# A change to a kernel

A Trainium2 kernel in raw Bass. Each change is traced through the code before it is run; then its result is given, and at the end why.

## The inputs

The reference program's inputs, by name, type and shape:

~~~text
x: float32 [4, 512, 256]
ctx_1024: float32 [4, 512, 256]
mask_1x1xSxS2_ik0: int32 [1, 1, 512, 512]
L0_xattn_Wq: float32 [256, 256]
L0_xattn_bq: float32 [256]
L0_xattn_Wk: float32 [256, 256]
L0_xattn_bk: float32 [256]
L0_xattn_Wv: float32 [256, 256]
L0_xattn_bv: float32 [256]
L0_xattn_Er: float32 [512, 16]
L0_ffn_router_w: float32 [8, 256]
L0_ffn_w1: float32 [8, 1024, 256]
L0_ffn_b1: float32 [8, 1024]
L0_ffn_w2: float32 [8, 256, 1024]
L0_ffn_b2: float32 [8, 256]
L1_xattn_w_q: float32 [256, 256]
L1_xattn_w_k: float32 [256, 256]
L1_xattn_w_v: float32 [256, 256]
L1_xattn_w_o: float32 [256, 256]
L1_ffn_w_gate: float32 [1024, 256]
L1_ffn_w_up: float32 [1024, 256]
L1_ffn_w_down: float32 [256, 1024]
~~~

## The kernel

This version passes the check below. Parts that the changes do not touch are left out, as marked.

~~~python
from contextlib import ExitStack
import concourse.bass as bass
from concourse import mybir
ALU = mybir.AluOpType
ACT = mybir.ActivationFunctionType
AX = mybir.AxisListType
F32 = mybir.dt.float32
BF16 = mybir.dt.bfloat16
I32 = mybir.dt.int32
U32 = mybir.dt.uint32
P = 128
B, S, D = 4, 512, 256
TOK = B * S
TT = TOK // P
DK = D // P
HEADS, DH = 16, 16
NBH = B * HEADS
# ... lines 18 to 23 stand in the diff
PIECES = 6
KP = PIECES * DH
RING = 4
GROUP = 4
ROUND = 2 * GROUP
VW = DH + 1
CG = 32
# ... lines 31 to 33 left out
def wait(eng, sem, value):
    if isinstance(value, int) and value <= 0:
        return
    eng.wait_ge(sem, value)
def build(nc, a, out):
    top = ExitStack()
    def dram(name, shape, dt):
# ... lines 41 to 46 stand in the diff
            return nc.alloc_semaphore(name)
        def sb(ctx, name, shape, dt=F32):
            return ctx.enter_context(nc.sbuf_tensor(name, shape, dt))
        def banks(ctx, name, n, dt=F32):
            return [ctx.enter_context(nc.psum_tensor(f"{name}{i}", [P, 512], dt)) for i in range(n)]
        x = sb(top, "x", [P, TT, D])
        xn = sb(top, "xn", [P, TT, D])
        xnT = sb(top, "xnT", [P, DK, TOK])
# ... lines 55 to 60 stand in the diff
                mv = sb(ctx, f"mv{tag}", [P, TT, 2])
                ve = sb(ctx, f"ve{tag}", [P, TT])
                sd = sb(ctx, f"sd{tag}", [P, TT])
                rs = sb(ctx, f"rs{tag}", [P, TT])
                t1 = sb(ctx, f"t1{tag}", [P, TT])
                t2 = sb(ctx, f"t2{tag}", [P, TT])
                ps = banks(ctx, f"lnps{tag}", 4)
                s_stat, s_var, s_sd, s_rs = (sem(f"s_{n}{tag}") for n in ("stat", "var", "sd", "rs"))
                s_xn, s_tr, s_ev = (sem(f"s_{n}{tag}") for n in ("xn", "tr", "ev"))
                block = ctx.enter_context(nc.Block())
                @block.vector
                def _(dve):
# ... lines 73 to 81 left out
                    nc.vector.tensor_scalar(ve[:, :], mv[:, :, 1], LN_EPS, None, ALU.add).then_inc(s_var, 1)
                    dve.wait_ge(s_sd, 1)
                    nc.vector.reciprocal(rs[:, :], sd[:, :]).then_inc(s_rs, 1)
                    dve.wait_ge(s_rs, 1)
                    nc.vector.tensor_tensor(t1[:, :], rs[:, :], rs[:, :], ALU.mult).then_inc(s_rs, 1)
# ... lines 87 to 97 left out
                def _(act):
                    act.wait_ge(s_var, 2)
                    nc.scalar.activation(sd[:, :], ve[:, :], ACT.Sqrt).then_inc(s_sd, 1)
                    for u in range(B * DK):
                        c, dk = divmod(u, DK)
                        act.wait_ge(s_tr, u + 1)
                        nc.scalar.copy(xnT[:, dk, c * S:(c + 1) * S], ps[u % 4][:, :]).then_inc(s_ev, 1)
                @block.tensor
                def _(pe):
                    if load_x:
                        pe.wait_ge(s_const, 32)
                    for u in range(B * DK):
                        c, dk = divmod(u, DK)
                        pe.wait_ge(s_xn, NI * (c + 1))
                        wait(pe, s_ev, u - 3)
                        for j in range(NI):
                            tr = nc.tensor.transpose(ps[u % 4][:, j * P:(j + 1) * P],
                                                     xn[:, c * NI + j, dk * P:(dk + 1) * P], ident[:, :])
                        tr.then_inc(s_tr, 1)
        def project(tag, w_q, w_k, w_v, b_q, b_k, b_v, V, ctxT):
            with ExitStack() as ctx:
# ... lines 119 to 126 left out
                s_w, s_mm, s_full, s_r1, s_p2, s_p3 = (sem(f"s_{n}{tag}") for n in ("w", "mm", "full", "r1", "p2", "p3"))
# ... lines 128 to 170 left out
                def _(act):
                    act.wait_ge(s_w, 16 * loads)
                    for g, (qk, c, eh) in enumerate(units):
                        act.wait_ge(s_mm, g + 1)
                        wait(act, s_p3, g - 1)
                        if g >= 2:
                            act.wait_ge(s_out[g % 2], STORES * (g // 2))
                        if b_q is not None:
                            bias = bqk[:, qk, eh:eh + 1]
                            nc.scalar.activation(full[:, g % 2, :], ps[g % 4][:, :], ACT.Identity, bias=bias)
                            nc.scalar.activation(pieces[:, g % 2, 0, :], ps[g % 4][:, :], ACT.Identity,
                                                 bias=bias).then_inc(s_full, 1)
                        else:
                            nc.scalar.copy(full[:, g % 2, :], ps[g % 4][:, :])
                            nc.scalar.copy(pieces[:, g % 2, 0, :], ps[g % 4][:, :]).then_inc(s_full, 1)
# ... lines 186 to 412 left out
                def _(pool):
                    pool.wait_ge(vals.s_zero, 3)
                    def step(n, r, it):
                        if r % GROUP == 0 and (h := group_of(n, r, it, 0)):
                            vals.spread_values(pool, *h)
                    run_heads(pool, 0, NBH - 1, step)
# ... lines 419 to 442 left out
        def masked_attention(mask_bias, maskT, identb):
# ... lines 444 to 446 left out
            with ExitStack() as ctx:
# ... lines 448 to 458 left out
                psM = ctx.enter_context(nc.psum_tensor("mpsM", [P, 1024], BF16))
# ... lines 460 to 465 left out
                def _(sp):
                    def step(n, r, it):
                        if h := stage_of(n, r, it, LOAD):
                            m, slot, turn = h
                            wait(sp, s_bmm, NI * (m - RING + 1))
                            load_head(sp, m, qk[slot][0:KP, :], s_qk[slot])
                    run_heads(sp, -LOAD, last, step)
                @block.tensor
                def _(pe):
                    pe.wait_ge(s_one, RING)
                    def step(n, r, it):
# ... lines 477 to 481 left out
                        for i in range(NI):
# ... lines 483 to 494 left out
                            if rows and i == 1:
# ... lines 496 to 498 left out
                                for k in range(NI):
                                    tr = nc.tensor.transpose(psM[KP:KP + 3, k * P:(k + 1) * P], mp[:, slot, k, 0:3], identb[:, :])
# ... lines 501 to 509 left out
                def _(pool):
                    pool.wait_ge(s_one, RING + 1)
                    pool.wait_ge(vals.s_zero, 3)
                    def step(n, r, it):
                        if r % GROUP == 0 and (h := group_of(n, r, it, 0)):
                            vals.spread_values(pool, *h)
                        if h := stage_of(n, r, it, SOFT):
                            m, slot, turn = h
# ... lines 518 to 532 left out
                def _(dve):
# ... lines 534 to 537 left out
                    def step(n, r, it):
                        if h := stage_of(n, r, it, SOFT):
                            m, slot, turn = h
                            wait(dve, s_soft, NI * m)
                            for i in range(NI):
                                dve.wait_ge(s_smm, NI * m + i + 1)
                                dve.sem_inc(s_seen, 1)
                                nc.vector.tensor_tensor_reduce(
                                    out=unused[:, i, :], in0=psS[i % 2][:, :], in1=mask_bias[:, i, :], scale=1.0, scalar=-3.0e38,
                                    op0=ALU.add, op1=ALU.max, accum_out=mx[:, slot, i:i + 1]).then_inc(s_soft, 1)
                        if r % GROUP == 2 and (h := group_of(n, r, it, 2)):
                            vals.divide(dve, *h)
                    run_heads(dve, -LOAD, last, step)
                @block.scalar
                def _(act):
                    def step(n, r, it):
# ... lines 554 to 556 left out
                        if late and r % GROUP == 0:
                            g, par = group_of(n, r, it, 0)
                            wait(act, vals.s_pv, NI * (g - 1))
                        for j in range(NI):
                            if late:
                                m, slot, turn = late
                                act.wait_ge(s_bmm, NI * m + j + 1)
                                nc.scalar.activation(PT[r][:, j, :], psB[j % 2][:, :], ACT.Exp, scale=1.0 / 4).then_inc(s_exp, 1)
                            if rows and j == 2:
                                m, slot, turn = rows
                                act.wait_ge(s_mt, m + 1)
                                nc.scalar.copy(qk[slot][KP:KM, 0:S], psM[KP:KM, 0:S]).then_inc(s_row, 1)
# ... lines 569 to 574 stand in the diff
            attn = xn[:, :, :].rearrange("p t d -> p (t d)").rearrange("p (m i d) -> p m i d", i=NI, d=DH)
            with ExitStack() as c0:
                ErP = sb(c0, "ErP", [KP, S], BF16)
                with ExitStack() as c1:
                    er = sb(c1, "er", [KP, S])
                    ep = sb(c1, "ep", [KP, 2, S])
                    eb = sb(c1, "eb", [KP, 3, S], BF16)
                    above = sb(c1, "above", [P, P])
                    s_er, s_above, s_cc, s_es, s_pick = (sem(f"s_{n}") for n in ("er", "above", "cc", "es", "pick"))
                    block = c1.enter_context(nc.Block())
                    @block.sync
                    def _(sp):
                        sp.dma_start(x[:, :, :], a["x"].rearrange("b (i p) d -> p (b i) d", p=P)).then_inc(s_const, 16)
                        sp.dma_start(ident[:, :], a["ident"]).then_inc(s_const, 16)
                        sp.dma_start(ctxT[:, :, :], a["ctxT"].rearrange("(k p) t -> p k t", p=P)).then_inc(s_ctx, 16)
# ... lines 590 to 595 stand in the diff
                            sp.dma_start(ErP[rows, :], eb[rows, piece, :]).then_inc(s_pick, 16)
# ... lines 597 to 602 stand in the diff
                        dve.wait_ge(s_const, 32)
                        nc.vector.tensor_copy(identb[:, :], ident[:, :]).then_inc(s_cc, 1)
                        dve.wait_ge(s_er, 16)
                        nc.vector.tensor_copy(eb[:, 0, :], er[:, :]).then_inc(s_es, 1)
                        dve.wait_ge(s_es, 1)
                        nc.vector.tensor_tensor(ep[:, 0, :], er[:, :], eb[:, 0, :], ALU.subtract).then_inc(s_es, 1)
# ... lines 609 to 611 left out
                        nc.vector.tensor_tensor(ep[:, 1, :], ep[:, 0, :], eb[:, 1, :], ALU.subtract).then_inc(s_es, 1)
# ... lines 613 to 618 left out
            def add_attention():
                s_res = sem("s_res")
                with nc.Block() as block:
                    @block.vector
                    def _(dve):
                        for b in range(B):
                            to = x[:, b * NI:(b + 1) * NI, :].rearrange("p i (h d) -> p i h d", d=DH)
                            src = attn[:, b * HEADS:(b + 1) * HEADS, :, :].rearrange("p h i d -> p i h d")
                            for i in range(NI):
                                nc.vector.tensor_tensor(to[:, i], to[:, i], src[:, i], ALU.add).then_inc(s_res, 1)
# ... lines 629 to 635 stand in the diff
                mask_bias = sb(c2, "mask_bias", [P, NI, S])
                maskT = sb(c2, "maskT", [P, NI, S], BF16)
                with ExitStack() as c3:
                    mask = sb(c3, "mask", [P, 2, NI, S], I32)
                    s_mask, s_mb = sem("s_mask"), sem("s_mb")
                    block = c3.enter_context(nc.Block())
                    @block.sync
                    def _(sp):
                        for n, name in enumerate(("mask", "maskT")):
                            sp.dma_start(mask[:, n, :, :], a[name].rearrange("a b (i p) s -> p (a b i) s", p=P)).then_inc(s_mask, 16)
                    @block.vector
                    def _(dve):
                        dve.wait_ge(s_mask, 32)
                        for n, to in enumerate((mask_bias, maskT)):
                            nc.vector.tensor_scalar(to[:, :, :], mask[:, n, :, :], 0.0, NEG, ALU.is_equal, ALU.mult).then_inc(s_mb, 1)
                masked_attention(mask_bias, maskT, identb)
            out_projection(nc, a, sem, sb, banks, x, attn, ident)
        layer_norm("d")
        ffn(nc, a, sem, sb, banks, x, xn, ident, out)
def out_projection(nc, a, sem, sb, banks, x, attn, ident):
    with ExitStack() as ctx:
        w = sb(ctx, "wo", [P, DK, D])
        aN = sb(ctx, "aN", [P, TT, D])
        aT = sb(ctx, "aT", [P, DK, TOK])
        pt = banks(ctx, "opt", 4)
        po = banks(ctx, "opo", 4)
        s_w, s_n, s_tr, s_ev, s_mm, s_x = (sem(f"s_op{n}") for n in ("w", "n", "tr", "ev", "mm", "x"))
        block = ctx.enter_context(nc.Block())
        @block.sync
        def _(sp):
            sp.dma_start(w[:, :, :], a["L1_WoT"].rearrange("(k p) e -> p k e", p=P)).then_inc(s_w, 16)
        @block.vector
        def _(dve):
            for t in range(TT):
                b, i = divmod(t, NI)
                nc.vector.tensor_copy(aN[:, t, :].rearrange("p (h d) -> p h d", d=DH),
                                      attn[:, b * HEADS:(b + 1) * HEADS, i, :]).then_inc(s_n, 1)
            for t in range(TT):
                dve.wait_ge(s_mm, t + 1)
                nc.vector.tensor_tensor(x[:, t, :], po[t % 4][:, 0:D], x[:, t, :], ALU.add).then_inc(s_x, 1)
        @block.tensor
        def _(pe):
            pe.wait_ge(s_w, 16)
            for c in range(B):
                for dk in range(DK):
                    u = c * DK + dk
                    pe.wait_ge(s_n, NI * (c + 1))
                    wait(pe, s_ev, u - 3)
                    for j in range(NI):
                        tr = nc.tensor.transpose(pt[u % 4][:, j * P:(j + 1) * P], aN[:, c * NI + j, dk * P:(dk + 1) * P], ident[:, :])
                    tr.then_inc(s_tr, 1)
                pe.wait_ge(s_ev, DK * (c + 1))
                for j in range(NI):
                    t = c * NI + j
                    wait(pe, s_x, t - 3)
                    for dk in range(DK):
                        mm = nc.tensor.matmul(po[t % 4][:, 0:D], aT[:, dk, t * P:(t + 1) * P], w[:, dk, :],
                                              start=(dk == 0), stop=(dk == DK - 1))
                    mm.then_inc(s_mm, 1)
        @block.scalar
        def _(act):
            for u in range(B * DK):
# ... lines 698 to 845 stand in the diff
        ws = sb(ctx, "ws", [P, 3])
        identb = sb(ctx, "identb", [P, P], BF16)
        with ExitStack() as c1:
            w = [sb(c1, f"wf{n}", [P, 2 * F]) for n in range(3)]
            r1 = sb(c1, "wr1", [P, 2 * F])
            r2 = sb(c1, "wr2", [P, 2 * F])
            asum = sb(c1, "asum", [P, 3])
            scale = sb(c1, "wscale", [P, 3])
            ones = sb(c1, "onesPP", [P, P])
            pm = banks(c1, "pm", 1)[0]
            s_w = [sem(f"s_fw{n}") for n in range(3)]
            s_one, s_sum, s_mm, s_sc, s_q = (sem(f"s_f{n}") for n in ("one", "sum", "mm", "sc", "q"))
            block = c1.enter_context(nc.Block())
            @block.sync
            def _(sp):
                for n, name in enumerate(("gateT", "upT", "downT")):
                    free = F if n < 2 else D
                    sp.dma_start(w[n][:, :].rearrange("p (k f) -> p k f", f=free),
                                 a[name].rearrange("(k p) f -> p k f", p=P)).then_inc(s_w[n], 16)
            @block.tensor
            def _(pe):
                pe.wait_ge(s_one, 1)
                pe.wait_ge(s_sum, 3)
                nc.tensor.matmul(pm[:, 0:3], ones[:, :], asum[:, :], start=True, stop=True).then_inc(s_mm, 1)
# ... lines 870 to 895 left out
        ys = sb(ctx, "ys", [P, TT])
# ... lines 897 to 911 left out
        ptx = [ctx.enter_context(nc.psum_tensor(f"ptx{i}", [P, F], BF16)) for i in range(2)]
        py = banks(ctx, "pfy", 2)
        s_a, s_s, s_r, s_xq, s_tr, s_ev = (sem(f"s_g{n}") for n in ("a", "s", "r", "xq", "tr", "ev"))
        s_g, s_u, s_si, s_h, s_ha, s_hs, s_hr, s_hq, s_ht, s_he, s_y, s_o = (
            sem(f"s_h{n}") for n in ("g", "u", "si", "h", "ha", "hs", "hr", "hq", "ht", "he", "y", "o"))
        s_st = [sem(f"s_st{i}") for i in range(2)]
        block = ctx.enter_context(nc.Block())
# ... lines 919 to 970 left out
        def _(sp):
            for t in range(TT):
                sp.wait_ge(s_o, t + 1)
                sp.dma_start(out_v[t], y[t % 2][:, :]).then_inc(s_st[t % 2], 16)
            for i in range(2):
                sp.wait_ge(s_st[i], 16 * TT // 2)
        @block.tensor
        def _(pe):
            for c in range(B):
                pe.wait_ge(s_xq, NI * (c + 1))
                wait(pe, s_ev, c - 1)
                for dk in range(DK):
                    for j in range(NI):
                        tr = nc.tensor.transpose(ptx[c % 2][:, (dk * NI + j) * P:(dk * NI + j + 1) * P],
                                                 xq[:, c * NI + j, dk * P:(dk + 1) * P], identb[:, :])
                tr.then_inc(s_tr, 1)
            def gate_up(t):
# ... lines 988 to 990 left out
                for n in range(2):
                    wait(pe, s_si, 2 * (t - 1) + n + 1)
                    for dk in range(DK):
                        mm = nc.tensor.matmul(pg[n][:, :], xqT[:, dk, t * P:(t + 1) * P], gq[:, dk, n * 512:(n + 1) * 512],
# ... lines 995 to 997 left out
                    for dk in range(DK):
                        mm = nc.tensor.matmul(pu[n][:, :], xqT[:, dk, t * P:(t + 1) * P], uq[:, dk, n * 512:(n + 1) * 512],
# ... lines 1000 to 1002 left out
            for t in range(TT):
# ... lines 1004 to 1008 left out
                for f in range(FB):
                    tr = nc.tensor.transpose(ptx[i][:, f * P:(f + 1) * P], hq[i][:, f * P:(f + 1) * P], identb[:, :])
# ... lines 1011 to 1013 left out
                for f in range(FB):
                    mm = nc.tensor.matmul(py[i][:, 0:D], hqT[i][:, f * P:(f + 1) * P], dq[:, f, :],
                                          start=(f == 0), stop=(f == FB - 1))
                mm.then_inc(s_y, 1)
        @block.scalar
        def _(act):
            for c in range(B):
                act.wait_ge(s_tr, c + 1)
                nc.scalar.copy(xqT[:, :, c * S:(c + 1) * S], ptx[c % 2][:, :].rearrange("p (k s) -> p k s", s=S)).then_inc(s_ev, 1)
            act.wait_ge(s_s, 3)
            def hidden_out(t):
                act.wait_ge(s_ht, t + 1)
                wait(act, s_y, t - 1)
                nc.scalar.copy(hqT[t % 2][:, :], ptx[t % 2][:, :]).then_inc(s_he, 1)
            for t in range(TT):
                wait(act, s_h, 2 * (t - 1))
                for n in range(2):
                    act.wait_ge(s_g, 2 * t + n + 1)
# ... lines 1032 to 1036 left out
def kernel(**inputs):
    import numpy as np
    import concourse.bacc as bacc
    from concourse.bass_utils import run_bass_kernel_spmd
# ... lines 1041 to 1046 stand in the diff
        "mask": g["mask_1x1xSxS2_ik0"], "maskT": t(g["mask_1x1xSxS2_ik0"]),
        "above": np.triu(np.ones((P, P), np.float32), 1),
        "ident": np.eye(P, dtype=np.float32),
        "iota": np.ascontiguousarray(np.broadcast_to(np.arange(E, dtype=np.float32), (P, E))),
        "L0_WqT": t(g["L0_xattn_Wq"]), "L0_WkT": t(g["L0_xattn_Wk"]), "L0_WvT": t(g["L0_xattn_Wv"]),
# ... lines 1052 to 1058 stand in the diff
    }
    nc = bacc.Bacc("TRN2", target_bir_lowering=False, num_devices=1)
    aps = {n: nc.dram_tensor(f"in_{n}", v.shape, mybir.dt.from_np(v.dtype), kind="ExternalInput").ap()
           for n, v in arrays.items()}
    out = nc.dram_tensor("out", (B, S, D), F32, kind="ExternalOutput").ap()
# ... lines 1064 to 1066 left out
~~~

## The check

Each version is built for the chip and then run in the instruction-level simulator with its race detector on. The run must end, and the outputs must be finite and agree with the reference within bounds. A version can fail by a data race, a semaphore race, a deadlock, NaN or inf, wrong values, a read of memory that it has not written, or a refusal by the build. The simulator fills memory that was never written with NaN and refuses most reads of bytes that still belong to an earlier tile. The race detector takes semaphore waits and drains, with what follows from them, as order. Queue order serves between TensorE's matmuls and transposes, except in the row-tile case below; on another engine it does not order a compute instruction's write after an earlier compute instruction's read, whatever the distance. It also counts as data races, when nothing orders them, two engines on one PSUM bank and 32-partition quadrant, reads included; two matmuls from different row tiles of one tiling mode into one bank and quadrant; and two Pool instructions in which different Q7 cores both read or both write the same 16 partitions, the cores being counted from each operand's start partition. A wait on an engine's compute instruction covers its earlier compute instructions. Most reads of SBUF or PSUM bytes last written under another tensor's name are refused, padding included.

## Change 1, to the kernel above

~~~diff
--- before.py
+++ after.py
@@ -18,6 +18,8 @@
 NI = S // P
 E, F, TOPK = 8, 1024, 2
 FB = F // P
+SLOT_TILES = (TOK * TOPK + E * (P - 1)) // P
+W1_ROW = DK * F + FB
 NEG = -2.0 ** 100
 LN_EPS = 1e-5
 MAGIC = 1.5 * 2.0 ** 23
@@ -41,6 +43,8 @@
         return nc.dram_tensor(name, shape, dt)
     packed = dram("packed", (PIECES, B, D, 2, S), BF16)
     REL_W = sum(w for unit in CAUSAL_UNITS for _, _, w in unit)
+    slots_in = dram("slots_in", (SLOT_TILES * P, D), F32)
+    slots_out = dram("slots_out", (SLOT_TILES * P, D), F32)
     rel = [dram(f"rel_{r}", (P, REL_W), F32) for r in range(RING)]
     with top:
         def sem(name):
@@ -55,6 +59,7 @@
         ident = sb(top, "ident", [P, P])
         s_const = sem("s_const")
         s_ctx = sem("s_ctx")
+        s_zeroed = sem("s_zeroed")
         def layer_norm(tag, load_x=False):
             with ExitStack() as ctx:
                 stats = sb(ctx, f"stats{tag}", [P, TT, 6])
@@ -569,6 +574,7 @@
                     run_heads(act, -LOAD, last, step)
         with ExitStack() as ctx:
             ctxT = sb(ctx, "ctxT", [P, DK, TOK])
+            zero_row = sb(ctx, "zero_row", [P, D])
             V = sb(ctx, "V", [P, NBH, NI, VW])
             identb = sb(ctx, "identb0", [P, P], BF16)
             dmask = sb(ctx, "dmask", [P, P], BF16)
@@ -590,6 +596,9 @@
                         er_t = a["ErT"].tensor
                         sp.dma_start(er[:, :], bass.AP(er_t, 0, [[0, PIECES], [S, DH], [1, S]])).then_inc(s_er, 16)
                         sp.dma_start(above[:, :], a["above"]).then_inc(s_above, 16)
+                        sp.wait_ge(s_cc, 1)
+                        sp.dma_start(slots_in[:, :].rearrange("(n p) d -> p n d", p=P),
+                                     zero_row[:, :].unsqueeze(1).broadcast_to([P, SLOT_TILES, D])).then_inc(s_zeroed, 16)
                         sp.wait_ge(s_es, 5)
                         for g, piece in enumerate(LK):
                             rows = slice(g * DH, (g + 1) * DH)
@@ -597,6 +606,7 @@
                         sp.wait_ge(s_pick, 16 * PIECES)
                     @block.vector
                     def _(dve):
+                        nc.vector.memset(zero_row[:, :], 0.0).then_inc(s_cc, 1)
                         nc.vector.memset(V[:, :, :, DH:VW], 1.0).then_inc(s_cc, 1)
                         dve.wait_ge(s_above, 16)
                         nc.vector.tensor_scalar(dmask[:, :], above[:, :], NEG, None, ALU.mult).then_inc(s_cc, 1)
@@ -629,7 +639,7 @@
             with nc.cleanup_on_exit():
                 add_attention()
                 layer_norm("b")
-                moe(nc, a, sem, sb, banks, x, xnT, ident)
+                moe(nc, a, sem, sb, banks, x, xn, xnT, ident, slots_in, slots_out, s_zeroed)
             layer_norm("c")
             project("c", a["L1_WqT"], a["L1_WkT"], a["L1_WvT"], None, None, None, V, ctxT)
             with ExitStack() as c2:
@@ -698,148 +708,300 @@
                 c, dk = divmod(u, DK)
                 act.wait_ge(s_tr, u + 1)
                 nc.scalar.copy(aT[:, dk, c * S:(c + 1) * S], pt[u % 4][:, :]).then_inc(s_ev, 1)
-def moe(nc, a, sem, sb, banks, x, xnT, ident):
+def moe(nc, a, sem, sb, banks, x, xn, xnT, ident, slots_in, slots_out, s_zeroed):
     with ExitStack() as ctx:
-        wtok = sb(ctx, "wtok", [P, TT, E])
-        with ExitStack() as c1:
-            rw = sb(c1, "rw", [P, DK, E])
-            iota = sb(c1, "iota", [P, E])
-            lg = sb(c1, "lg", [P, TT, E])
-            best = sb(c1, "best", [P, TT, 8])
-            bidx = sb(c1, "bidx", [P, TT, 8], U32)
-            idx = sb(c1, "idx", [P, TT, 8])
-            d12 = sb(c1, "d12", [P, TT])
-            e12 = sb(c1, "e12", [P, TT])
-            p1 = sb(c1, "p1", [P, TT])
-            p2 = sb(c1, "p2", [P, TT])
-            den = sb(c1, "den", [P, TT])
-            oh = sb(c1, "oh", [P, 2, TT, E])
-            pl = banks(c1, "pl", 1)[0]
-            s_w, s_mm, s_lg, s_b, s_i, s_d, s_e, s_p, s_oh = (sem(f"s_ro{n}") for n in ("w", "mm", "lg", "b", "i", "d", "e", "p", "oh"))
-            block = c1.enter_context(nc.Block())
-            @block.sync
-            def _(sp):
-                sp.dma_start(rw[:, :, :], a["routerT"].rearrange("(k p) e -> p k e", p=P)).then_inc(s_w, 16)
-                sp.dma_start(iota[:, :], a["iota"]).then_inc(s_w, 16)
-            @block.tensor
-            def _(pe):
-                pe.wait_ge(s_w, 32)
-                for t in range(TT):
-                    for dk in range(DK):
-                        mm = nc.tensor.matmul(pl[:, t * E:(t + 1) * E], xnT[:, dk, t * P:(t + 1) * P], rw[:, dk, :],
-                                              start=(dk == 0), stop=(dk == DK - 1))
-                mm.then_inc(s_mm, 1)
-            @block.scalar
-            def _(act):
-                act.wait_ge(s_d, 1)
-                nc.scalar.activation(e12[:, :], d12[:, :], ACT.Exp).then_inc(s_e, 1)
-            @block.vector
-            def _(dve):
-                dve.wait_ge(s_mm, 1)
-                nc.vector.tensor_copy(lg[:, :, :].rearrange("p t e -> p (t e)"), pl[:, 0:TT * E]).then_inc(s_lg, 1)
-                dve.wait_ge(s_lg, 1)
-                for t in range(TT):
-                    nc.vector.max(best[:, t, :], lg[:, t, :]).then_inc(s_b, 1)
-                for t in range(TT):
-                    dve.wait_ge(s_b, t + 1)
-                    last = nc.vector.max_index(bidx[:, t, :], best[:, t, :], lg[:, t, :])
-                last.then_inc(s_i, 1)
-                nc.vector.tensor_tensor(d12[:, :], best[:, :, 1], best[:, :, 0], ALU.subtract).then_inc(s_d, 1)
-                dve.wait_ge(s_i, 1)
-                nc.vector.tensor_copy(idx[:, :, :], bidx[:, :, :]).then_inc(s_i, 1)
-                dve.wait_ge(s_e, 1)
-                nc.vector.tensor_scalar(den[:, :], e12[:, :], 1.0, None, ALU.add).then_inc(s_p, 1)
-                dve.wait_ge(s_p, 1)
-                nc.vector.reciprocal(p1[:, :], den[:, :]).then_inc(s_p, 1)
-                dve.wait_ge(s_p, 2)
-                nc.vector.tensor_tensor(p2[:, :], e12[:, :], p1[:, :], ALU.mult).then_inc(s_p, 1)
-                dve.wait_ge(s_i, 2)
-                dve.wait_ge(s_w, 32)
-                for n in range(2):
-                    nc.vector.tensor_tensor(oh[:, n, :, :], iota[:, :].unsqueeze(1).broadcast_to([P, TT, E]),
-                                            idx[:, :, n:n + 1].broadcast_to([P, TT, E]), ALU.is_equal).then_inc(s_oh, 1)
-                dve.wait_ge(s_p, 3)
-                for n, p in enumerate((p1, p2)):
-                    dve.wait_ge(s_oh, n + 1)
-                    nc.vector.tensor_tensor(oh[:, n, :, :], oh[:, n, :, :], p[:, :].unsqueeze(2).broadcast_to([P, TT, E]),
-                                            ALU.mult).then_inc(s_oh, 1)
-                dve.wait_ge(s_oh, 4)
-                nc.vector.tensor_tensor(wtok[:, :, :], oh[:, 0, :, :], oh[:, 1, :, :], ALU.add).then_inc(s_oh, 1)
-        w1 = [sb(ctx, f"w1_{i}", [P, DK, F]) for i in range(2)]
-        w2 = [sb(ctx, f"w2_{i}", [P, FB, D]) for i in range(2)]
-        b1 = [sb(ctx, f"b1_{i}", [P, FB]) for i in range(2)]
-        b2 = [sb(ctx, f"b2_{i}", [1, D]) for i in range(2)]
-        ones = sb(ctx, "ones1", [1, P])
-        hT = [sb(ctx, f"hT{i}", [P, FB, S]) for i in range(2)]
-        ph = banks(ctx, "ph", 4)
-        py = banks(ctx, "py", 2)
-        s_w = [sem(f"s_moew{i}") for i in range(2)]
-        s_h, s_g, s_y, s_x, s_one = (sem(f"s_moe{n}") for n in ("h", "g", "y", "x", "one"))
-        NS = 2 * B
-        block = ctx.enter_context(nc.Block())
-        def run(eng, step):
-            for s in range(NS):
-                step(s, s, 0)
-            with eng.Fori(1, E // 2) as it:
-                for s in range(NS):
-                    step(it * NS + s, s, it)
+        prob = sb(ctx, "prob", [P, TOPK, TT])
+        slot_of = sb(ctx, "slot_of", [P, TOPK * TT], U32)
+        expert_of = sb(ctx, "expert_of", [P, SLOT_TILES], I32)
+        with ExitStack() as c2:
+            w2 = sb(c2, "w2", [P, E, FB * D])
+            s_w2 = sem("s_moew2")
+            s_scattered = sem("s_scattered")
+            route(nc, a, sem, sb, banks, xn, xnT, prob, slot_of, expert_of, w2, s_w2, slots_in, s_zeroed, s_scattered)
+            experts(nc, a, sem, sb, banks, ident, expert_of, w2, s_w2, slots_in, slots_out, s_scattered)
+        combine(nc, sem, sb, x, prob, slot_of, slots_out)
+def route(nc, a, sem, sb, banks, xn, xnT, prob, slot_of, expert_of, w2, s_w2, slots_in, s_zeroed, s_scattered):
+    C = TT * E
+    with ExitStack() as c1:
+        rw = sb(c1, "rw", [P, DK, E])
+        iota = sb(c1, "iota", [P, E])
+        tile_no = sb(c1, "tile_no", [P, SLOT_TILES])
+        before = sb(c1, "before", [P, P])
+        prior = sb(c1, "prior", [P, TOPK, TOPK * C])
+        same = sb(c1, "same", [P, E])
+        ones = sb(c1, "onesr", [P, P])
+        lg = sb(c1, "lg", [P, TT, E])
+        best = sb(c1, "best", [P, TT, 8])
+        bidx = sb(c1, "bidx", [P, TT, 8], U32)
+        idx = sb(c1, "idx", [P, TT, 8])
+        d12 = sb(c1, "d12", [P, TT])
+        e12 = sb(c1, "e12", [P, TT])
+        den = sb(c1, "den", [P, TT])
+        chosen = sb(c1, "chosen", [P, TOPK, C])
+        totals = sb(c1, "totals", [P, TOPK, P])
+        place = sb(c1, "place", [P, TOPK * C])
+        picked = sb(c1, "picked", [P, TOPK * C])
+        slot = sb(c1, "slot", [P, TOPK * TT])
+        frac = sb(c1, "frac", [P, E])
+        whole = sb(c1, "whole", [P, E])
+        tiles = sb(c1, "tiles", [P, E])
+        ends = sb(c1, "ends", [P, E + 1])
+        past = sb(c1, "past", [P, SLOT_TILES, E])
+        past_n = sb(c1, "past_n", [P, SLOT_TILES])
+        expert = sb(c1, "expert", [P, SLOT_TILES])
+        pl = banks(c1, "pl", 1)[0]
+        pt = banks(c1, "ptot", 1)[0]
+        pr = banks(c1, "prank", 1)[0]
+        pc = banks(c1, "pcount", 1)[0]
+        s_w, s_k, s_mm, s_lg, s_b, s_i, s_d, s_e, s_p, s_oh, s_tot, s_totc, s_rank, s_cnt, s_one, s_place, s_slot = (
+            sem(f"s_ro{n}") for n in ("w", "k", "mm", "lg", "b", "i", "d", "e", "p", "oh", "tot", "totc", "rank",
+                                      "cnt", "one", "place", "slot"))
+        block = c1.enter_context(nc.Block())
         @block.sync
         def _(sp):
-            def load(e, i, s):
-                wait(sp, s_y, s)
-                sp.dma_start(w1[i][:, :, :], a["w1T"][bass.ds(e, 1), :, :].rearrange("a (k p) f -> p (a k) f", p=P)).then_inc(s_w[i], 16)
-                sp.dma_start(w2[i][:, :, :], a["w2T"][bass.ds(e, 1), :, :].rearrange("a (k p) d -> p (a k) d", p=P)).then_inc(s_w[i], 16)
-                sp.dma_start(b1[i][:, :], a["b1"][bass.ds(e, 1), :, :].rearrange("a p k -> p (a k)")).then_inc(s_w[i], 16)
-                sp.dma_start(b2[i][:, :], a["b2"][bass.ds(e, 1), :]).then_inc(s_w[i], 16)
-            for e in range(2):
-                load(e, e, 0)
-            with sp.Fori(1, E // 2) as it:
-                for i in range(2):
-                    load(2 * it + i, i, 4 * B * (2 * it + i - 1))
+            sp.dma_start(rw[:, :, :], a["routerT"].rearrange("(k p) e -> p k e", p=P)).then_inc(s_w, 16)
+            for dst, name in ((iota, "iota"), (tile_no, "tile_no"), (before, "above"), (same, "same")):
+                sp.dma_start(dst[:, :], a[name]).then_inc(s_k, 16)
+            sp.dma_start(prior[:, :, :], a["prior"]).then_inc(s_k, 16)
+            for e in range(E):
+                sp.dma_start(w2[:, e, :], a["w2p"][e]).then_inc(s_w2, 16)
         @block.tensor
         def _(pe):
+            pe.wait_ge(s_w, 16)
+            for t in range(TT):
+                for dk in range(DK):
+                    mm = nc.tensor.matmul(pl[:, t * E:(t + 1) * E], xnT[:, dk, t * P:(t + 1) * P], rw[:, dk, :],
+                                          start=(dk == 0), stop=(dk == DK - 1))
+            mm.then_inc(s_mm, 1)
             pe.wait_ge(s_one, 1)
-            def step(n, s, it):
-                i, c = divmod(s, B)
-                if c == 0:
-                    pe.wait_ge(s_w[i], 64 * (it + 1))
-                for f in range(FB):
-                    wait(pe, s_g, n * FB + f - 3)
-                    for dk in range(DK):
-                        mm = nc.tensor.matmul(ph[f % 4][:, :], w1[i][:, dk, f * P:(f + 1) * P], xnT[:, dk, c * S:(c + 1) * S],
-                                              start=(dk == 0), stop=(dk == DK - 1))
-                    mm.then_inc(s_h, 1)
-                pe.wait_ge(s_g, (n + 1) * FB)
-                for j in range(NI):
-                    wait(pe, s_x, n * NI + j - 1)
-                    for f in range(FB):
-                        nc.tensor.matmul(py[j % 2][:, 0:D], hT[s % 2][:, f, j * P:(j + 1) * P], w2[i][:, f, :],
-                                         start=(f == 0), stop=False)
-                    nc.tensor.matmul(py[j % 2][:, 0:D], ones[:, :], b2[i][:, :], start=False, stop=True).then_inc(s_y, 1)
-            run(pe, step)
+            pe.wait_ge(s_oh, TOPK)
+            pe.wait_ge(s_k, 16 * 5)
+            for k in range(TOPK):
+                mm = nc.tensor.matmul(pt[:, k * P:(k + 1) * P], chosen[:, k, :], ones[:, :], start=True, stop=True)
+            mm.then_inc(s_tot, 1)
+            nc.tensor.matmul(pr[:, 0:TOPK * C], before[:, :], chosen[:, :, :].rearrange("p k c -> p (k c)"),
+                             start=True, stop=False)
+            pe.wait_ge(s_totc, 1)
+            for k in range(TOPK):
+                mm = nc.tensor.matmul(pc[:, 0:E], totals[:, k, :], same[:, :], start=(k == 0), stop=(k == TOPK - 1))
+            mm.then_inc(s_cnt, 1)
+            for k in range(TOPK):
+                mm = nc.tensor.matmul(pr[:, 0:TOPK * C], totals[:, k, :], prior[:, k, :], start=False, stop=(k == TOPK - 1))
+            mm.then_inc(s_rank, 1)
         @block.scalar
         def _(act):
-            def step(n, s, it):
-                i, c = divmod(s, B)
-                if c == 0:
-                    act.wait_ge(s_w[i], 64 * (it + 1))
-                wait(act, s_y, NI * (n - 1))
-                for f in range(FB):
-                    act.wait_ge(s_h, n * FB + f + 1)
-                    nc.scalar.activation(hT[s % 2][:, f, :], ph[f % 4][:, :], ACT.Gelu, bias=b1[i][:, f:f + 1]).then_inc(s_g, 1)
-            run(act, step)
+            act.wait_ge(s_d, 1)
+            nc.scalar.activation(e12[:, :], d12[:, :], ACT.Exp).then_inc(s_e, 1)
         @block.vector
         def _(dve):
             nc.vector.memset(ones[:, :], 1.0).then_inc(s_one, 1)
-            def step(n, s, it):
-                i, c = divmod(s, B)
-                for j in range(NI):
-                    t = c * NI + j
-                    dve.wait_ge(s_y, n * NI + j + 1)
-                    w = wtok[:, t, i:i + 1] if isinstance(it, int) else wtok[:, t, bass.ds(2 * it + i, 1)]
-                    nc.vector.scalar_tensor_tensor(out=x[:, t, :], in0=py[j % 2][:, 0:D], scalar=w, in1=x[:, t, :],
-                                                   op0=ALU.mult, op1=ALU.add).then_inc(s_x, 1)
-            run(dve, step)
+            nc.vector.memset(ends[:, 0:1], 0.0).then_inc(s_one, 1)
+            dve.wait_ge(s_mm, 1)
+            nc.vector.tensor_copy(lg[:, :, :].rearrange("p t e -> p (t e)"), pl[:, 0:TT * E]).then_inc(s_lg, 1)
+            dve.wait_ge(s_lg, 1)
+            for t in range(TT):
+                nc.vector.max(best[:, t, :], lg[:, t, :]).then_inc(s_b, 1)
+            for t in range(TT):
+                dve.wait_ge(s_b, t + 1)
+                last = nc.vector.max_index(bidx[:, t, :], best[:, t, :], lg[:, t, :])
+            last.then_inc(s_i, 1)
+            nc.vector.tensor_tensor(d12[:, :], best[:, :, 1], best[:, :, 0], ALU.subtract).then_inc(s_d, 1)
+            dve.wait_ge(s_i, 1)
+            nc.vector.tensor_copy(idx[:, :, :], bidx[:, :, :]).then_inc(s_i, 1)
+            dve.wait_ge(s_i, 2)
+            dve.wait_ge(s_k, 16 * 5)
+            for k in range(TOPK):
+                nc.vector.tensor_tensor(chosen[:, k, :].rearrange("p (t e) -> p t e", e=E),
+                                        iota[:, :].unsqueeze(1).broadcast_to([P, TT, E]),
+                                        idx[:, :, k:k + 1].broadcast_to([P, TT, E]), ALU.is_equal).then_inc(s_oh, 1)
+            dve.wait_ge(s_tot, 1)
+            nc.vector.tensor_copy(totals[:, :, :].rearrange("p k c -> p (k c)"), pt[:, 0:TOPK * P]).then_inc(s_totc, 1)
+            dve.wait_ge(s_e, 1)
+            nc.vector.tensor_scalar(den[:, :], e12[:, :], 1.0, None, ALU.add).then_inc(s_p, 1)
+            dve.wait_ge(s_p, 1)
+            nc.vector.reciprocal(prob[:, 0, :], den[:, :]).then_inc(s_p, 1)
+            dve.wait_ge(s_p, 2)
+            nc.vector.tensor_tensor(prob[:, 1, :], e12[:, :], prob[:, 0, :], ALU.mult).then_inc(s_p, 1)
+            dve.wait_ge(s_cnt, 1)
+            nc.vector.tensor_scalar(frac[:, :], pc[:, 0:E], 1.0 / P, (P - 1) / P - 0.5 + 0.5 / P,
+                                    ALU.mult, ALU.add).then_inc(s_place, 1)
+            dve.wait_ge(s_place, 1)
+            nc.vector.tensor_scalar(whole[:, :], frac[:, :], MAGIC, None, ALU.add).then_inc(s_place, 1)
+            dve.wait_ge(s_place, 2)
+            nc.vector.tensor_scalar(tiles[:, :], whole[:, :], MAGIC, None, ALU.subtract).then_inc(s_place, 1)
+            dve.wait_ge(s_place, 3)
+            dve.wait_ge(s_one, 2)
+            for e in range(E):
+                dve.wait_ge(s_place, 3 + e)
+                nc.vector.tensor_tensor(ends[:, e + 1:e + 2], ends[:, e:e + 1], tiles[:, e:e + 1], ALU.add).then_inc(s_place, 1)
+            dve.wait_ge(s_place, 3 + E)
+            dve.wait_ge(s_rank, 1)
+            nc.vector.scalar_tensor_tensor(out=place[:, :].rearrange("p (t e) -> p t e", e=E),
+                                           in0=ends[:, 0:E].unsqueeze(1).broadcast_to([P, TOPK * TT, E]), scalar=float(P),
+                                           in1=pr[:, 0:TOPK * C].rearrange("p (t e) -> p t e", e=E),
+                                           op0=ALU.mult, op1=ALU.add).then_inc(s_slot, 1)
+            dve.wait_ge(s_slot, 1)
+            nc.vector.tensor_tensor(picked[:, :], place[:, :], chosen[:, :, :].rearrange("p k c -> p (k c)"),
+                                    ALU.mult).then_inc(s_slot, 1)
+            dve.wait_ge(s_slot, 2)
+            nc.vector.tensor_reduce(slot[:, :], picked[:, :].rearrange("p (t e) -> p t e", e=E), AX.X, ALU.add).then_inc(s_slot, 1)
+            dve.wait_ge(s_slot, 3)
+            nc.vector.tensor_copy(slot_of[:, :], slot[:, :]).then_inc(s_slot, 1)
+            nc.vector.tensor_tensor(past[:, :, :], tile_no[:, :].unsqueeze(2).broadcast_to([P, SLOT_TILES, E]),
+                                    ends[:, 1:E + 1].unsqueeze(1).broadcast_to([P, SLOT_TILES, E]), ALU.is_ge).then_inc(s_slot, 1)
+            dve.wait_ge(s_slot, 5)
+            nc.vector.tensor_reduce(past_n[:, :], past[:, :, :], AX.X, ALU.add).then_inc(s_slot, 1)
+            dve.wait_ge(s_slot, 6)
+            nc.vector.tensor_scalar(expert[:, :], past_n[:, :], float(E - 1), None, ALU.min).then_inc(s_slot, 1)
+            dve.wait_ge(s_slot, 7)
+            nc.vector.tensor_copy(expert_of[:, :], expert[:, :]).then_inc(s_slot, 1)
+        @block.gpsimd
+        def _(pool):
+            pool.wait_ge(s_slot, 4)
+            pool.wait_ge(s_zeroed, 16)
+            for k in range(TOPK):
+                for t in range(TT):
+                    c = k * TT + t
+                    pool.indirect_dma_start(slots_in[:, :], bass.IndirectOffsetOnAxis(slot_of[:, c:c + 1], 0),
+                                            xn[:, t, :], None).then_inc(s_scattered, 16)
+def experts(nc, a, sem, sb, banks, ident, expert_of, w2, s_w2, slots_in, slots_out, s_scattered):
+    RING3 = 3
+    with ExitStack() as ctx:
+        w1 = [sb(ctx, f"w1_{i}", [P, W1_ROW]) for i in range(RING3)]
+        b2 = [sb(ctx, f"b2_{i}", [P, D]) for i in range(RING3)]
+        xs = [sb(ctx, f"xs{i}", [P, D]) for i in range(RING3)]
+        xT = [sb(ctx, f"xT{i}", [P, DK, P]) for i in range(RING3)]
+        hT = [sb(ctx, f"hT{i}", [P, FB, P]) for i in range(RING3)]
+        ys = [sb(ctx, f"ys{i}", [P, D]) for i in range(RING3)]
+        px = banks(ctx, "px", 2)
+        ph = banks(ctx, "ph", 2)
+        py = banks(ctx, "py", 2)
+        s_w1 = [sem(f"s_moew1{i}") for i in range(RING3)]
+        s_st = [sem(f"s_moest{i}") for i in range(RING3)]
+        s_xt, s_xc, s_h, s_hd, s_g, s_y, s_ye = (sem(f"s_moe{n}") for n in ("xt", "xc", "h", "hd", "g", "y", "ye"))
+        HALF = FB // 2
+        LOADS = 3 * 16
+        block = ctx.enter_context(nc.Block())
+        def run(eng, first, last, step):
+            for n in range(first, RING3):
+                step(n, n % RING3, n // RING3)
+            rounds = SLOT_TILES // RING3 - 1
+            with eng.Fori(1, rounds) as it:
+                for r in range(RING3):
+                    step(it * RING3 + r, r, it)
+            for n in range(rounds * RING3, last + 1):
+                step(n, n % RING3, n // RING3)
+        def tile_at(n, r, it, ahead):
+            if isinstance(n, int) and not 0 <= n + ahead < SLOT_TILES:
+                return None
+            return n + ahead, (r + ahead) % RING3, it + (r + ahead) // RING3
+        def rows_of(n):
+            return bass.ds(n * P, P)
+        @block.sync
+        def _(sp):
+            sp.wait_ge(s_scattered, 16 * TOPK * TT)
+            def step(n, r, it):
+                if h := tile_at(n, r, it, 2):
+                    m, i, turn = h
+                    e = sp.value_load(expert_of[0:1, bass.ds(m, 1)], min_val=0, max_val=E - 1)
+                    wait(sp, s_hd, m - 2)
+                    sp.dma_start(w1[i][:, :], a["w1p"][bass.ds(e, 1), :, :].rearrange("a p w -> p (a w)")).then_inc(s_w1[i], 16)
+                    sp.dma_start(xs[i][:, :], slots_in[rows_of(m), :]).then_inc(s_w1[i], 16)
+                    wait(sp, s_ye, m - 2)
+                    sp.dma_start(b2[i][:, :], a["b2"][bass.ds(e, 1), :].broadcast_to([P, D])).then_inc(s_w1[i], 16)
+                if h := tile_at(n, r, it, -1):
+                    m, i, turn = h
+                    sp.wait_ge(s_ye, m + 1)
+                    sp.dma_start(slots_out[rows_of(m), :], ys[i][:, :]).then_inc(s_st[i], 16)
+            run(sp, -2, SLOT_TILES, step)
+            for i in range(RING3):
+                sp.wait_ge(s_st[i], 16 * (SLOT_TILES // RING3))
+        @block.tensor
+        def _(pe):
+            pe.wait_ge(s_w2, 16 * E)
+            def step(n, r, it):
+                if h := tile_at(n, r, it, 1):
+                    m, i, turn = h
+                    pe.wait_ge(s_w1[i], LOADS * (turn + 1))
+                    wait(pe, s_xc, m)
+                    for dk in range(DK):
+                        tr = nc.tensor.transpose(px[0][:, dk * P:(dk + 1) * P], xs[i][:, dk * P:(dk + 1) * P], ident[:, :])
+                    tr.then_inc(s_xt, 1)
+                if h := tile_at(n, r, it, 0):
+                    m, i, turn = h
+                    pe.wait_ge(s_xc, m + 1)
+                    for half in range(2):
+                        wait(pe, s_g, 2 * (m - 1) + half + 1)
+                        for q in range(HALF):
+                            f = half * HALF + q
+                            for dk in range(DK):
+                                mm = nc.tensor.matmul(ph[half][:, q * P:(q + 1) * P],
+                                                      w1[i][:, dk * F + f * P:dk * F + (f + 1) * P], xT[i][:, dk, :],
+                                                      start=(dk == 0), stop=(dk == DK - 1))
+                        mm.then_inc(s_h, 1)
+                    mm = nc.tensor.transpose(px[1][:, 0:P], xT[i][:, 0, :], ident[:, :])
+                    mm.then_inc(s_hd, 1)
+                if h := tile_at(n, r, it, -1):
+                    m, i, turn = h
+                    e = pe.value_load(expert_of[0:1, bass.ds(m, 1)], min_val=0, max_val=E - 1)
+                    pe.wait_ge(s_g, 2 * (m + 1))
+                    wait(pe, s_ye, m)
+                    for f in range(FB):
+                        mm = nc.tensor.matmul(py[0][:, 0:D], hT[i][:, f, :],
+                                              w2[:, bass.ds(e, 1), f * D:(f + 1) * D].rearrange("p a d -> p (a d)"),
+                                              start=(f == 0), stop=(f == FB - 1))
+                    mm.then_inc(s_y, 1)
+            run(pe, -1, SLOT_TILES, step)
+        @block.scalar
+        def _(act):
+            def step(n, r, it):
+                if h := tile_at(n, r, it, 0):
+                    m, i, turn = h
+                    wait(act, s_y, m - 2)
+                    for half in range(2):
+                        act.wait_ge(s_h, 2 * m + half + 1)
+                        for q in range(HALF):
+                            f = half * HALF + q
+                            g = nc.scalar.activation(hT[i][:, f, :], ph[half][:, q * P:(q + 1) * P], ACT.Gelu,
+                                                     bias=w1[i][:, DK * F + f:DK * F + f + 1])
+                        g.then_inc(s_g, 1)
+            run(act, 0, SLOT_TILES - 1, step)
+        @block.vector
+        def _(dve):
+            def step(n, r, it):
+                if h := tile_at(n, r, it, 1):
+                    m, i, turn = h
+                    dve.wait_ge(s_xt, m + 1)
+                    wait(dve, s_h, 2 * (m - 2))
+                    nc.vector.tensor_copy(xT[i][:, :, :].rearrange("p k t -> p (k t)"), px[0][:, 0:D]).then_inc(s_xc, 1)
+                if h := tile_at(n, r, it, -1):
+                    m, i, turn = h
+                    dve.wait_ge(s_y, m + 1)
+                    if not isinstance(m, int) or m >= RING3:
+                        dve.wait_ge(s_st[i], 16 * turn)
+                    nc.vector.tensor_tensor(ys[i][:, :], py[0][:, 0:D], b2[i][:, :], ALU.add).then_inc(s_ye, 1)
+            run(dve, -1, SLOT_TILES, step)
+def combine(nc, sem, sb, x, prob, slot_of, slots_out):
+    with ExitStack() as ctx:
+        got = sb(ctx, "got", [P, TT, TOPK, D])
+        s_got = [sem(f"s_got{i}") for i in range(TT)]
+        s_x = sem("s_combined")
+        block = ctx.enter_context(nc.Block())
+        @block.gpsimd
+        def _(pool):
+            for t in range(TT):
+                for k in range(TOPK):
+                    c = k * TT + t
+                    pool.indirect_dma_start(got[:, t, k, :], None, slots_out[:, :],
+                                            bass.IndirectOffsetOnAxis(slot_of[:, c:c + 1], 0)).then_inc(s_got[t], 16)
+        @block.vector
+        def _(dve):
+            for t in range(TT):
+                dve.wait_ge(s_got[t], 16 * TOPK)
+                for k in range(TOPK):
+                    wait(dve, s_x, TOPK * t + k)
+                    nc.vector.scalar_tensor_tensor(out=x[:, t, :], in0=got[:, t, k, :], scalar=prob[:, k, t:t + 1],
+                                                   in1=x[:, t, :], op0=ALU.mult, op1=ALU.add).then_inc(s_x, 1)
 def ffn(nc, a, sem, sb, banks, x, xn, ident, out):
     with ExitStack() as ctx:
         wq = [sb(ctx, f"wq{n}", [P, 2 * F], BF16) for n in range(3)]
@@ -1041,6 +1203,7 @@
     g = {n: np.asarray(v) for n, v in inputs.items()}
     t = lambda v: np.ascontiguousarray(np.swapaxes(v, -1, -2))
     cols = lambda v: np.ascontiguousarray(np.swapaxes(v.reshape(*v.shape[:-1], -1, P), -1, -2))
+    by_partition = lambda v: np.ascontiguousarray(np.swapaxes(v.reshape(E, -1, P, v.shape[-1]), 1, 2).reshape(E, P, -1))
     arrays = {
         "x": g["x"],
         "ctxT": t(g["ctx_1024"].reshape(TOK, D)),
@@ -1052,7 +1215,12 @@
         "L0_bq": cols(g["L0_xattn_bq"]), "L0_bk": cols(g["L0_xattn_bk"]), "L0_bv": g["L0_xattn_bv"],
         "ErT": t(g["L0_xattn_Er"]),
         "routerT": t(g["L0_ffn_router_w"]),
-        "w1T": t(g["L0_ffn_w1"]), "w2T": t(g["L0_ffn_w2"]), "b1": cols(g["L0_ffn_b1"]), "b2": g["L0_ffn_b2"],
+        "w1p": np.ascontiguousarray(np.concatenate([by_partition(t(g["L0_ffn_w1"])), cols(g["L0_ffn_b1"])], axis=-1)),
+        "w2p": by_partition(t(g["L0_ffn_w2"])), "b2": g["L0_ffn_b2"],
+        "tile_no": np.ascontiguousarray(np.broadcast_to(np.arange(SLOT_TILES, dtype=np.float32), (P, SLOT_TILES))),
+        "same": np.tile(np.eye(E, dtype=np.float32), (TT, 1)),
+        "prior": np.ascontiguousarray(np.kron(np.triu(np.ones((TOPK * TT,) * 2, np.float32), 1), np.eye(E, dtype=np.float32))
+                                      .reshape(TOPK, P, TOPK * P).swapaxes(0, 1)),
         "L1_WqT": t(g["L1_xattn_w_q"]), "L1_WkT": t(g["L1_xattn_w_k"]), "L1_WvT": t(g["L1_xattn_w_v"]),
         "L1_WoT": t(g["L1_xattn_w_o"]),
         "gateT": t(g["L1_ffn_w_gate"]), "upT": t(g["L1_ffn_w_up"]), "downT": t(g["L1_ffn_w_down"]),
~~~

### Trace

1. The diff, hunk by hunk.
- Constants: SLOT_TILES = (4096 + 8·127)//128 = 39; W1_ROW = 2·1024 + 8 = 2056.
- DRAM `slots_in`, `slots_out`, each [4992, 256].
- Semaphore `s_zeroed`; SBUF `zero_row` [P, 256].
- SP zero-fills `slots_in` after `s_cc` reaches 1; DVE memsets `zero_row` first, with one more `s_cc` increment.
- `moe` is replaced by `route` (4 PSUM banks, indirect scatter), `experts` (6 banks, rings of 3, 39 tiles) and `combine` (indirect gather into `got`).
- Host arrays: `w1p` (weights with b1 appended), `w2p`, `tile_no`, `same`, `prior`.

2. Zero fill. The memset is the first DVE instruction of its block and brings `s_cc` to 1; SP waits for 1 and then issues the DMA. The source repeats 39 times with step 0, which the Trainium skill's DMA page allows for a source. Runs are 128·39 = 4992, or 312 per engine, far under 65,535. `zero_row` lives in the outer `ctx`, so an in-flight read stays valid. Pool does `pool.wait_ge(s_zeroed, 16)` before scattering. Any other users of `s_cc` in lines 609 to 618 are left out.

3. Routing counts. `s_k` receives iota, tile_no, before, same and prior: 5·16 = 80, as waited. `pt` column group k holds count[c] broadcast along j, with separate starts on disjoint columns and no accumulation. `pr` starts with `before`ᵀ·chosen (earlier partitions), then adds totals·prior. `pc` is another bank, so its start does not clear `pr`'s bits. `prior[c,k,col]` is kron(triu, eye) at row k·128+c, and c = t·8+e matches the order in `chosen`.

4. Does the ceiling work? The constant is 127/128 − 0.5 + 0.5/128 = 0.49609. Count 0 gives 0.496 → 0; count 1 gives 0.504 → 1; count 128 gives 1.496 → 1; count 129 gives 1.504 → 2. `s_place` runs 1, 2, 3, then 4 to 11, and the wait is for 3+E = 11. `ends[0]` is memset, and `s_one` ≥ 2 is waited. At most 39 tiles can be needed, so every slot is in bounds.

5. `s_slot`: place 1, picked 2, slot 3, slot_of 4, past 5, past_n 6, expert 7, expert_of 8. Each dependent read waits for its producer; `past` reads `ends`, which was already waited. `place` has one PSUM input. Pool waits for 4, which is `slot_of`. The 32 scatters give 512 = 16·TOPK·TT, as SP awaits. Ranks are unique, so no row repeats. Rows not filled stay zero and are computed as finite, unused values.

6. Space in `experts`, bytes per partition: x, xn, xnT and ident 49,664; ctxT, zero_row, V, identb and dmask 35,328; w2 65,536; small moe tiles about 400; rings 24,672 + 3,072·4 + 12,288 = 49,248. The total is about 200,200 against about 212,800. It fits, with more than 12 KB to spare. `got` (32 KiB) comes after w2 is released.

7. Loop bounds. The old `Fori(1, E // 2)` covered rounds 1 to 3, so the end is exclusive. `Fori(1, 12)` covers n = 3 to 35; n = 36 up to `last` follow. SP at n = −2 has r = 1, it = −1, and ahead 2 gives m = 0, i = 0, turn = 0. At n = 36, m = 38; at n = 37, none. At n = 39, ahead −1 gives the store of tile 38. Every tile is loaded and stored once.

8. PSUM and rings. `px[0]`: PE waits `s_xc` ≥ m before overwriting. `ph[half]`: waits `s_g` ≥ 2(m−1)+half+1. `py[0]`: waits `s_ye` ≥ m. `hT[i]`: ACT waits `s_y` ≥ m−2, so tile m−3 is consumed. `ys[i]`: DVE waits `s_st[i]` ≥ 16·turn. `b2[i]`: SP waits `s_ye` ≥ m−2.

9. `xT[i]`: DVE waits `s_h` ≥ 2(m−2), yet the extra transpose `nc.tensor.transpose(px[1][:, 0:P], xT[i][:, 0, :], ident[:, :])` reads `xT` after the second `s_h`. Is that open? DVE also waits `s_xt` ≥ m+1, raised by PE at step m−1, later than that transpose at step m−3. A wait on an engine's compute instruction covers its earlier compute instructions, so it closes.

10. `w1[i]` has two readers. PE reads the weights, and ACT reads the bias: `bias=w1[i][:, DK * F + f:DK * F + f + 1]`, columns 2048 to 2055. SP overwrites all 2056 columns after only `wait(sp, s_hd, m - 2)`. Does `s_hd` cover ACT's reads of tile m−3? Take m = 3, i = 0, SP step n = 1, which waits for `s_hd` ≥ 1. PE raises it on tile 0 after both halves and the extra transpose. For tile 0 the waits on `s_g` are for −1 and 0, which `wait` skips, and the transpose targets `px[1]`, with no wait on ACT. So `s_hd` = 1 says nothing of ACT.

11. Can SP have learned of ACT otherwise? At n = 0 the wait on `s_ye` is for 0 and is skipped, and there is no store. At n = 1, the wait `s_ye` ≥ 1 and the store of tile 0 come after the `w1[0]` DMA is issued. Meanwhile ACT's second half on tile 0 starts at `s_h` = 2, only one transpose ahead of `s_hd`, and has four activations reading columns 2052 to 2055 of `w1[0]`. Nothing orders these reads before the DMA's write.

12. Middle trip m = 20: `s_hd` ≥ 18 covers PE on tile 17. PE on tile 17 waited `s_g` ≥ 34, which is ACT through tile 16. Earlier SP waits reach `s_ye` ≥ 17, tiles through 16. ACT on tile 17 stays unordered, so the gap recurs every turn. The last load, m = 38, has the same gap against tile 35.

13. Remaining places. `s_w1[i]` collects 48 per turn and PE waits 48(turn+1); the next turn's increments start only after `s_hd`, later than PE's wait. The SP-PE-DVE waits always point to earlier tiles, so no cycle shows. In `combine`, all of `slots_out` is written and its stores waited; `s_got[t]` takes 32; `x` updates are chained by `s_x`.

14. Weighing: values, counts, space and the other ring reuses close. One fault stands: the DMA of tile m into `w1[i]` is unordered with ScalarE's bias reads for tile m−3, from m = 3 on. The missing order holds on every schedule, so the race detector is expected to report a data race in SBUF.

Verdict before the run: it fails with a data race (chance of passing: 5 in 100).

### Result

The version failed with a data race.

~~~text
RaceCondition: Single-core race (core 0)
WRITE(w1_0) without proper synchronization with prior op READ(w1_0) which is Activation instruction #516, but this WRITE is only synchronized with Activation instructions through #515. The current op is SDMA packets on HWDGE queue of SP (qSPDynamicHW) engines 0,1,2,3,4,5,6,7,8,9,10,11,12,13,14,15 (#281 on engine 0).
Prior Instruction I-4843 : ACT Activation wait:S[s_moeh]>=1 out=[dt.float32@hT0_set:[[1024, 128], [1, 128]]] in=[dt.float32@ph0_set:[[512, 128], [1, 128]], dt.float32@w1_0_set+2048:[[2056, 128], [1, 1]], 1, 0] func=ActivationFunctionType.Gelu 
Current Instruction I-3759 :  SP DMACopy out=[dt.float32@w1_0_set:[[2056, 128], [1, 2056]], R64[SP_bcreg0_lo:SP_bcreg0_hi]] in=[dt.float32@in_w1p_set:R[SP_tmp_3757][[2056, 128], [1, 2056]], R64[SP_bcreg0_lo:SP_bcreg0_hi]] queue=qSPDynamicHW mode=Copy oob_is_err=True cce_op=AluOpType.bypass single_packet=False ant_dge_precooked=True  update:S[s_moew10]+=16
~~~

## Trying a fix

Steps 10 and 11 found it. The message's WRITE is SP's load of tile 3 into `w1_0`. Its READ, #516, wait `s_moeh` >= 1 and offset 2048, is ScalarE's first bias read for tile 0. Only #515 is ordered. The load needs `s_g` >= 2(m-2).

~~~diff
--- before.py
+++ after.py
@@ -906,4 +906,5 @@
                     e = sp.value_load(expert_of[0:1, bass.ds(m, 1)], min_val=0, max_val=E - 1)
                     wait(sp, s_hd, m - 2)
+                    wait(sp, s_g, 2 * (m - 2))
                     sp.dma_start(w1[i][:, :], a["w1p"][bass.ds(e, 1), :, :].rearrange("a p w -> p (a w)")).then_inc(s_w1[i], 16)
                     sp.dma_start(xs[i][:, :], slots_in[rows_of(m), :]).then_inc(s_w1[i], 16)
~~~

`s_g` rises twice per tile, so 2(m-2) covers every bias read through tile m-3, both halves; tile 3 now waits for 2. No new cycle appears: the later wait for `s_ye` >= m-2 in the same step already depends on those activations through PE. The increments come from one engine in order, and no space is added. The remaining risk is a fault hidden in later tiles, in `combine` or in left-out lines, and it weighs little. Chance of passing: 89 in 100.

The patched version passed the check.

The run confirms that the added wait clears the race and leaves no other fault in the check; it did not run on a chip. The patch cures the fault: `s_g` at 2(m-2) orders both bias halves before the reload. "Only #515 is ordered" is wrong: the message says "through #515". The loads of `w1[i]` and `xs[i]` can no longer overlap those activations. The `s_hd` wait and its transpose remain, now redundant.

## Why change 1 failed

The rule is in the stated check: between engines, only semaphore waits, drains and what follows from them count as order. Before the change, `wait(sp, s_y, s)` guarded the reload, and TensorE raised `s_y` only after `pe.wait_ge(s_g, (n + 1) * FB)`, so ScalarE's bias reads came first.

A chip could be harmed: the Trainium skill's overview calls unsynced concurrent access a real hazard, and a late bias read could take another expert's bias. Not run.

The trace in hindsight. Step 10 decided it, by asking whether `s_hd` covers the second reader of `w1[i]`; step 11 showed that no earlier SP wait fills the gap. Step 11 stresses the second half's four reads, while the message names the first half's first read; step 10's finding covers both.

Recounted and sound: 39 tiles, 2056 columns, the skipped `s_g` waits for -1 and 0, 34 increments covering tiles through 16, and about 200,200 bytes.

The result settles the doubt on the `w1` reuse. The patched version's run agrees with the trace on the counts, the space and the other rings. Step 13's "always point to earlier tiles" is too broad: `pe.wait_ge(s_xc, m + 1)` in the step of tile m waits for tile m itself; its finding that no cycle shows holds. Step 2 left open whether left-out lines hold other `s_cc` users.

To carry over. When more than one engine reads a ring buffer, here for weights and a bias, check that the reload is ordered after every reader: for example by a wait on each reader's own semaphore, as in the patch, or by a "done" semaphore whose engine waited for the other reader before raising it.
